# A change to a kernel

A Trainium2 kernel in raw Bass. Each change is traced through the code before it is run; then its result is given, and at the end why.

## The inputs

From the reference program:

~~~python
kernel_name = 'mk_decoder_preln_d2_seqx_r8_4de48b'
~~~

The reference program's inputs, by name, type and shape:

~~~text
x: float32 [64, 64, 256]
ctx_512: float32 [64, 64, 64]
L0_attn_norm_scale: float32 [256]
L0_attn_in_proj_w: float32 [256, 1284]
L0_attn_conv_weight: float32 [4, 512]
L0_attn_conv_bias: float32 [512]
L0_attn_A_log: float32 [4]
L0_attn_dt_bias: float32 [4]
L0_attn_D: float32 [512]
L0_attn_out_proj_w: float32 [512, 256]
L0_xattn_Wq: float32 [2048, 256]
L0_xattn_w_kc_q: float32 [16, 128, 192]
L0_xattn_w_kc_kv: float32 [16, 128, 64]
L0_xattn_W_qr: float32 [16, 192, 64]
L0_xattn_W_kr: float32 [16, 64, 64]
L0_xattn_Wo: float32 [256, 2048]
L0_ffn_Wr: float32 [256, 7]
L0_ffn_br: float32 [7]
L0_ffn_gate_bias: float32 [7]
L0_ffn_Wup: float32 [7, 256, 256]
L0_ffn_bup: float32 [7, 256]
L0_ffn_Wgate: float32 [7, 256, 256]
L0_ffn_bgate: float32 [7, 256]
L0_ffn_Wdown: float32 [7, 256, 256]
L0_ffn_bdown: float32 [7, 256]
L0_ffn_Wsu: float32 [256, 256]
L0_ffn_bsu: float32 [256]
L0_ffn_Wsg: float32 [256, 256]
L0_ffn_bsg: float32 [256]
L0_ffn_Wsd: float32 [256, 256]
L0_ffn_bsd: float32 [256]
L1_attn_time_decay: float32 [256]
L1_attn_time_first: float32 [256]
L1_attn_time_mix_key: float32 [1, 1, 256]
L1_attn_time_mix_value: float32 [1, 1, 256]
L1_attn_time_mix_receptance: float32 [1, 1, 256]
L1_attn_Wk: float32 [256, 256]
L1_attn_Wv: float32 [256, 256]
L1_attn_Wr: float32 [256, 256]
L1_attn_Wo: float32 [256, 256]
L1_ffn_gate_w: float32 [64, 256]
L1_ffn_mask_up_w: float32 [8, 256, 8]
L1_ffn_gate_proj_w: float32 [8, 176, 256]
L1_ffn_up_proj_w: float32 [8, 176, 256]
L1_ffn_down_proj_w: float32 [8, 256, 176]
L1_ffn_inv_map: int32 [8, 8]
~~~

## The kernel

This version passes the check below. Parts that the changes do not touch are left out, as marked.

~~~python
from contextlib import ExitStack
import numpy as np
import concourse.bass as bass
from concourse import mybir
ALU = mybir.AluOpType
ACT = mybir.ActivationFunctionType
F32 = mybir.dt.float32
U32 = mybir.dt.uint32
I32 = mybir.dt.int32
AX = mybir.AxisListType.X
P = 128
NT = 32
# ... lines 13 to 16 left out
NPAIR = (27, 11)
NJ = 2 * sum(NPAIR)
# ... lines 19 to 22 left out
CONSTS = {"ident": 128, "tri": 64, "gt": 128, "cos": 64, "sin": 64, "mg": 8, "eid": 1,
# ... lines 24 to 112 left out
class Steps:
    def __init__(self, sems, names):
        self.sems, self.names = sems, names.split()
        self.count = [0] * len(sems)
    def at(self, n, name):
        return self.sems[n % len(self.sems)], n // len(self.sems) * len(self.names) + self.names.index(name) + 1
    def sig(self, n, name):
        sem, value = self.at(n, name)
        self.count[n % len(self.sems)] += 1
        assert self.count[n % len(self.sems)] == value, (n, name)
        return sem, 1
class Loads:
    def __init__(self, sem, each=1):
        self.sem, self.each = sem, each
    def sig(self):
        return self.sem, 16
    def at(self, n=0):
        return self.sem, 16 * self.each * (n + 1)
class Banks:
    def __init__(self, tensors, full, rings):
        self.tensors, self.full_s, self.rings = tensors, full, rings
        self.turn = {name: 0 for name in rings}
        self.uses = [0] * len(tensors)
        self.freed = [None] * len(tensors)
        self.place, self.before = {}, {}
    def take(self, ring, key, steps, n, name):
        banks = self.rings[ring]
        b = banks[self.turn[ring] % len(banks)]
        self.turn[ring] += 1
        self.place[key], self.before[key] = (b, self.uses[b]), self.freed[b]
        self.uses[b] += 1
        self.freed[b] = (steps, n, name)
        return self.tensors[b]
    def used(self, key):
        return self.before[key] is not None
    def empty(self, key):
        steps, n, name = self.before[key]
        return steps.at(n, name)
    def made(self, key):
        return self.full_s[self.place[key][0]], 1
    def full(self, key):
        b, k = self.place[key]
        return self.full_s[b], k + 1
    def of(self, key):
        return self.tensors[self.place[key][0]]
def weave(parts):
    at = [[start + turns[0], i] for i, (start, turns, _) in enumerate(parts)]
    piece = [0] * len(parts)
    while at:
        now = min(at)
        i = now[1]
        start, turns, program = parts[i]
        piece[i] += 1
        if next(program, "end") == "end":
            at.remove(now)
        else:
            now[0] = max(now[0], start + turns[min(piece[i], len(turns) - 1)])
def build(nc, t, out):
    ctx = ExitStack()
    with ctx:
        def sb(name, n, parts=P, dt=F32):
            return ctx.enter_context(nc.sbuf_tensor(name, [parts, n], dt))
        def sem(name):
            return ctx.enter_context(nc.semaphore(name))
        def steps(name, lanes, names):
            return Steps([sem(f"{name}_{i}") for i in range(lanes)], names)
        SB = {n: sb("c_" + n, w) for n, w in {**CONSTS, **PARAMS}.items()}
        EARLY = sb("EARLY", 2568 + 1024 + 2048 + 2048)
# ... lines 181 to 189 left out
        PR = sb("PR", 224)[:, :].rearrange("p (e t) -> p e t", e=7)
        pAB = sb("pAB", 64)[:, :].rearrange("p (a t) -> p a t", a=2)
        posi = sb("posi", 64, P, U32)[:, :].rearrange("p (a t) -> p a t", a=2)
        tei = sb("tei", 2 * NJ, P, I32)[:, :].rearrange("p (a t) -> p a t", a=2)
        BD = sb("BD", 7 * 256)
        bsd = sb("bsd", 256)
        hd = nc.dram_tensor("rows_by_token", (NT * P, 256), F32).ap()
        htd = nc.dram_tensor("columns_by_block", (NBLK, P, 512), F32).ap()
        hs_d = [nc.dram_tensor(f"rows_by_slot{p}", (2 * NPAIR[p] * P, 256), F32).ap() for p in range(2)]
        ys_d = [nc.dram_tensor(f"results_by_slot{p}", (2 * NPAIR[p] * P, 256), F32).ap() for p in range(2)]
        AR = [sb(f"arena{i}", 5680) for i in range(3)]
        small = [sb(f"small{i}", 400) for i in range(4)]
        bank = Banks([ctx.enter_context(nc.psum_tensor(f"ps{i}", [P, 512], F32)) for i in range(8)],
                     [sem(f"full{i}") for i in range(8)],
                     RINGS)
        ident = SB["ident"][:, :]
        w_in = EARLY[:, 0:2568].rearrange("p (k n) -> p k n", k=2)
        w_out = EARLY[:, 2568:3592].rearrange("p (k n) -> p k n", k=4)
        Aw = EARLY[:, 3592:5640].rearrange("p (k n) -> p k n", k=2)
        Bw = EARLY[:, 5640:7688].rearrange("p (h n) -> p h n", h=8)
        convw = SB["convw"][:, :].rearrange("p (f k) -> p f k", f=4)
        kvro = SB["w_kvro"][:, :].rearrange("p (m k n) -> p m k n", m=4, k=2)
        mix = SB["mix"][:, :].rearrange("p (m k) -> p m k", m=3)
        omx = om[:, :].rearrange("p (m k) -> p m k", m=3)
        td65v = td65[:, :].rearrange("p (k b s) -> p k b s", k=2, b=NB)
        tdn, tfn = acst[:, 16:18], SB["tdf"][:, 2:4]
# ... lines 216 to 226 left out
        class Lane:
            def __init__(self, arena, base=0, store=None):
                self.arena, self.base, self.store, self.top = arena, base, store, 0
# ... lines 230 to 239 left out
        l_x = [Loads(sem(f"l_x{n}")) for n in range(8)]
        l_ident, l_win = Loads(sem("l_ident")), Loads(sem("l_win"), 2)
        l_s1 = Loads(sem("l_s1"), 7)
        l_wout = Loads(sem("l_wout"))
        l_rope, l_mix, l_invt = Loads(sem("l_rope"), 2), Loads(sem("l_mix"), 2), Loads(sem("l_invt"))
        l_prod = [Loads(sem(f"l_prod{i}"), 6) for i in range(2)]
        l_bias = Loads(sem("l_bias"), 2)
        l_shared, l_tab = Loads(sem("l_shared"), 5), Loads(sem("l_tab"), 6)
        l_up, l_gate, l_down = (Loads(sem(f"l_{name}")) for name in ("up", "gate", "down"))
        l_clear = Loads(sem("l_clear"), 4)
        l_ffn, l_wd = Loads(sem("l_ffn"), 3), Loads(sem("l_wd"))
        v0 = steps("v0", 1, "half win0 win1 aneg om tdn tda tdb bd")
        a0 = steps("a0", 1, "alog tdf")
        g0 = steps("g0", 1, "z65 zrow neg")
# ... lines 254 to 271 left out
        s1v = steps("s1v", 2, "stat aggr var hl0 h0 hl1 h1 z az mz "
                    + " ".join(f"c{f}{d}" for f in range(4) for d in range(4)) + " dt la cbm m y0 y1 x0 x1")
        s1a = steps("s1a", 2, "hT ex ln s0 s1 g0 g1 bc xt0 xt1 E")
        s1g = steps("s1g", 2, "rs q2 q3 q4 rr xa gh0 gh1 yg0 yg1")
        def pe_s1(e, n):
# ... lines 277 to 281 left out
            for c in range(2):
                for i in range(TB):
                    m = e.transpose(ps[:, c * 256 + i * P:c * 256 + i * P + P], L.h[:, i, c * P:c * P + P], ident)
# ... lines 285 to 292 left out
            for i in range(TB):
                for c in range(2):
                    m = e.matmul(ps[:, 4 * i:4 * i + 4], L.hT[:, c, i * P:i * P + P], w_in[:, c, 1024:1028],
                                 start=c == 0, stop=c == 1, skip_group_check=True)
            m.then_inc(*bank.made(k("dt")))
            for name, c0, by, last in (("c0", 512, s1v, "c13"), ("c1", 768, s1v, "c33"), ("g0", 0, s1a, "g0"),
                                       ("g1", 256, s1a, "g1"), ("bc", 1028, s1a, "bc")):
                yield
                ps = bank.take("s1", k(name), by, n, last)
                if bank.used(k(name)):
                    e.wait_ge(*bank.empty(k(name)))
                for f in range(2):
                    for c in range(2):
                        m = e.matmul(ps[:, f * 256:f * 256 + 256], w_in[:, c, c0 + f * P:c0 + f * P + P], L.hT[:, c, :],
                                     start=c == 0, stop=c == 1, skip_group_check=True)
                m.then_inc(*bank.made(k(name)))
            def turned(i):
                ps = bank.take("s1", k(f"xt{i}"), s1a, n, f"xt{i}")
                e.wait_ge(*s1a.at(n, "s1"))
                if bank.used(k(f"xt{i}")):
                    e.wait_ge(*bank.empty(k(f"xt{i}")))
                for f in range(4):
                    m = e.transpose(ps[:, f * P:f * P + P], L.sT[:, f, i * P:i * P + P], ident)
                m.then_inc(*bank.made(k(f"xt{i}")))
            yield
            turned(0)
# ... lines 319 to 323 left out
            for i in range(TB):
                for b in range(2):
                    ts = slice(i * P + 64 * b, i * P + 64 * b + 64)
                    m = e.matmul(ps[64 * b:64 * b + 64, 64 * i:64 * i + 64], L.BC[:, 0, ts], L.BC[:, 1, ts], start=True,
                                 stop=True, skip_group_check=True)
            m.then_inc(*bank.made(k("cb")))
            yield
            turned(1)
# ... lines 332 to 336 left out
            e.matmul(ps[:, :], SB["gt"][:, :], L.Gh.rearrange("p t f n -> p (t f n)"), start=True, stop=True,
                     skip_group_check=True).then_inc(*bank.made(k("L")))
# ... lines 339 to 345 left out
            for f in range(4):
                for i in range(TB):
                    for d in range(2):
                        for b in range(2):
                            rows, cols, c0 = slice(64 * b, 64 * b + 64), slice(64 * d, 64 * d + 64), i * 256 + f * 64
                            m = e.matmul(ys[b][cols, c0:c0 + 64], L.xt[rows, i, f, cols], L.Gh[rows, i, f, :], start=True,
                                         stop=True, skip_group_check=True)
                            if f == 3 and i == 1 and d == 1:
                                m.then_inc(*bank.made(k(f"y{b}")))
            for i in range(TB):
# ... lines 356 to 362 left out
                for f in range(4):
                    m = e.matmul(ps[:, 0:256], L.xt[:, i, f, :], w_out[:, f, :], start=f == 0, stop=f == 3,
                                 skip_group_check=True)
# ... lines 366 to 376 left out
        def dve_s1(e, n):
# ... lines 378 to 403 left out
            for g in range(2):
                e.wait_ge(*bank.full(k(f"c{g}")))
                for f in (2 * g, 2 * g + 1):
                    src = bank.of(k(f"c{g}"))[:, f % 2 * 256:f % 2 * 256 + 256]
                    s3 = src.rearrange("p (b s) -> p b s", b=NB)
                    c3 = L.cv[:, f, :].rearrange("p (b s) -> p b s", b=NB)
                    e.tensor_scalar(L.cv[:, f, :], src, convw[:, f, 3:4], SB["convb"][:, f:f + 1], ALU.mult,
# ... lines 411 to 455 left out
        def act_s1(e, n):
            L, k = s1[n % 2], lambda g: ("s1", n, g)
            e.wait_ge(*bank.full(k("T")))
            e.activation(L.hT[:, :, :], bank.of(k("T"))[:, :].rearrange("p (k n) -> p k n", k=2),
                         ACT.Copy).then_inc(*s1a.sig(n, "hT"))
# ... lines 461 to 477 left out
            e.activation(L.BC[:, :, :], bank.of(k("bc"))[:, :].rearrange("p (f n) -> p f n", f=2),
                         ACT.Copy).then_inc(*s1a.sig(n, "bc"))
            for i in range(TB):
# ... lines 481 to 483 left out
                e.activation(L.xt[:, i, :, :], bank.of(k(f"xt{i}"))[:, :].rearrange("p (f n) -> p f n", f=4),
                             ACT.Copy).then_inc(*s1a.sig(n, f"xt{i}"))
# ... lines 486 to 489 left out
        def pool_s1(e, n):
            L, k, t0 = s1[n % 2], lambda g: ("s1", n, g), n * TB
            e.wait_ge(*s1v.at(n, "var"))
            if n == 0:
                e.wait_ge(*v0.at(0, "half"))
# ... lines 495 to 514 left out
            for h in range(2):
                yield
                e.wait_ge(*s1v.at(n, f"y{h}"))
                if h == 0:
                    e.wait_ge(*s1a.at(n, "g1"))
# ... lines 520 to 525 left out
        for base in (AR[2], BIG):
# ... lines 527 to 533 left out
            L.g1 = at.cut(2 * 4 * 64, 96).rearrange("p (c h d) -> p c h d", c=2, h=4)
            L.g2 = at.cut(4 * 64).rearrange("p (h d) -> p h d", h=4)
            pr.append(L)
        prv = steps("prv", 2, "g1 g2 B")
        pra = steps("pra", 2, "A")
        def sp_prod(e, n):
# ... lines 540 to 543 left out
            for dst, src in ((L.wqr, t["wqr"][:, hs, :]), (L.wkr, t["wkr"][:, hs, :]), (L.wkcq, t["wkcq"][:, :, hs, :]),
                             (L.wq, t["wq"][:, hs, :]), (L.wkc, t["wkc"][:, hs, :]), (L.wo, t["wo"][:, hs, :])):
                e.dma_start(dst, src).then_inc(*l_prod[n % 2].sig())
            yield
        def pe_prod(e, n):
            L, k = pr[n % 2], lambda g: ("prod", n, g)
            ps = bank.take("s2", k("g1"), prv, n, "g1")
            e.wait_ge(*l_prod[n % 2].at(n // 2))
            if bank.used(k("g1")):
                e.wait_ge(*bank.empty(k("g1")))
            for c in range(2):
                for h in range(4):
                    m = e.matmul(ps[0:96, (4 * c + h) * 64:(4 * c + h) * 64 + 64], L.wqr[:, h, c * 96:c * 96 + 96],
                                 L.wkr[:, h, :], start=True, stop=True, skip_group_check=True)
            m.then_inc(*bank.made(k("g1")))
# ... lines 559 to 562 left out
            for q in range(2):
                for e2 in range(2):
                    m = e.matmul(ps[64 * e2:64 * e2 + 64, q * 256:q * 256 + 256], L.wkc[:, 2 * q + e2, :],
                                 L.wo[:, 2 * q + e2, :], start=True, stop=True, skip_group_check=True)
# ... lines 567 to 569 left out
            e.wait_ge(*prv.at(n, "g1"))
            if bank.used(k("g2")):
                e.wait_ge(*bank.empty(k("g2")))
            for h in range(4):
                for c in range(2):
                    m = e.matmul(ps[:, h * 64:h * 64 + 64], L.wkcq[:, c, h, :], L.g1[:, c, h, :], start=c == 0,
                                 stop=c == 1, skip_group_check=True)
# ... lines 577 to 582 left out
            for c in range(2):
                for h in range(4):
                    m = e.matmul(ps[:, (4 * c + h) * 64:(4 * c + h) * 64 + 64], L.wq[:, h, c * P:c * P + P], L.g2[:, h, :],
                                 start=True, stop=True, skip_group_check=True)
            m.then_inc(*bank.made(k("A")))
        def dve_prod(e, n):
            L, k = pr[n % 2], lambda g: ("prod", n, g)
            e.wait_ge(*bank.full(k("g1")))
            e.tensor_copy(L.g1[:, :, :, :], bank.of(k("g1"))[0:96, :].rearrange("p (c h d) -> p c h d", c=2, h=4)
                          ).then_inc(*prv.sig(n, "g1"))
# ... lines 593 to 600 left out
        def act_prod(e, n):
            e.wait_ge(*bank.full(("prod", n, "A")))
            e.activation(Aw[:, :, n * 256:n * 256 + 256], bank.of(("prod", n, "A"))[:, :].rearrange("p (k n) -> p k n", k=2),
                         ACT.Copy).then_inc(*pra.sig(n, "A"))
            yield
        s2 = []
        for i, base in enumerate((AR[2], BIG)):
# ... lines 608 to 610 left out
            L.BD, L.BDT = (L.cut(512).rearrange("p (b d) -> p b d", b=NB) for _ in range(2))
# ... lines 612 to 619 left out
        s2v = steps("s2v", 2, "stat aggr var nm kv mx00 sb00 mx01 sb01 sm00 rc00 sm01 rc01 mx10 sb10 mx11 sb11 sm10 rc10 "
                              "sm11 rc11 x0 x1")
        s2a = steps("s2a", 2, "h hT kT q0 q1 q2 q3 ex00 ex01 pt00 pt01 ex10 ex11 cx00 cx01 pt10 pt11 cx10 cx11")
        s2g = steps("s2g", 2, "zb rs mr rope np00 np01 np10 np11")
        l_ctx = [Loads(sem(f"l_ctx{i}"), 2) for i in range(2)]
# ... lines 625 to 635 left out
        def pe_s2(e, n):
# ... lines 637 to 641 left out
            for j in range(NB):
                m = e.transpose(ps[:, j * P:j * P + P], L.BD[:, j, :], ident)
# ... lines 644 to 649 left out
            for c in range(2):
                for i in range(TB):
                    m = e.transpose(ps[:, c * 256 + i * P:c * 256 + i * P + P], L.h[:, i, c * P:c * P + P], ident)
# ... lines 653 to 687 left out
            def turn(i, g):
                ps = bank.take("s2", k(f"t{i}{g}"), s2a, n, f"pt{i}{g}")
                if g == 0:
                    e.wait_ge(*s2g.at(n, f"np{i}1"))
                if bank.used(k(f"t{i}{g}")):
                    e.wait_ge(*bank.empty(k(f"t{i}{g}")))
                for q in range(4):
                    m = e.transpose(ps[:, q * P:q * P + P], L.Pm[:, 4 * g + q, :], ident)
                m.then_inc(*bank.made(k(f"t{i}{g}")))
# ... lines 697 to 713 left out
            def project(i):
# ... lines 715 to 718 left out
                for q in range(8):
                    m = e.matmul(ps[:, 0:256], L.qT[:, q, i * P:i * P + P], Bw[:, q, :], start=q == 0, stop=q == 7,
                                 skip_group_check=True)
# ... lines 722 to 744 left out
        def dve_s2(e, n):
# ... lines 746 to 753 left out
            for e2 in range(2):
                rows = slice(64 * e2, 64 * e2 + 64)
                m = e.tensor_tensor(L.BD[rows, :, rows], L.R1[rows, :, :], L.R2[rows, :, :], ALU.add)
            m.then_inc(*s2v.sig(n, "kv"))
            def shift(i, a):
                src = bank.of(k(f"sc{i}{a}"))[:, :].rearrange("p (h l) -> p h l", h=8)
                m8 = L.mx[i][:, 8 * a:8 * a + 8]
                e.wait_ge(*bank.full(k(f"sc{i}{a}")))
                e.tensor_reduce(m8, src, AX, ALU.max).then_inc(*s2v.sig(n, f"mx{i}{a}"))
# ... lines 763 to 765 left out
                e.tensor_tensor(L.Pm[:, :, 64 * a:64 * a + 64], src, m8.unsqueeze(2).broadcast_to([P, 8, 64]),
# ... lines 767 to 809 left out
        def act_s2(e, n):
# ... lines 811 to 814 left out
            e.activation(L.hT[:, :, :], bank.of(k("T"))[:, :].rearrange("p (k n) -> p k n", k=2),
                         ACT.Copy).then_inc(*s2a.sig(n, "hT"))
            yield
            e.wait_ge(*bank.full(k("kT")))
            e.activation(L.BDT[:, :, :], bank.of(k("kT"))[:, :].rearrange("p (b n) -> p b n", b=NB),
                         ACT.Copy).then_inc(*s2a.sig(n, "kT"))
            for g in range(4):
                yield
                e.wait_ge(*bank.full(k(f"q{g}")))
                e.activation(L.qT[:, 2 * g:2 * g + 2, :], bank.of(k(f"q{g}"))[:, :].rearrange("p (f n) -> p f n", f=2),
                             ACT.Copy).then_inc(*s2a.sig(n, f"q{g}"))
# ... lines 826 to 829 left out
            def turned(i, g):
                e.wait_ge(*bank.full(k(f"t{i}{g}")))
                e.activation(L.PT[:, 4 * g:4 * g + 4, :], bank.of(k(f"t{i}{g}"))[:, :].rearrange("p (h n) -> p h n", h=4),
                             ACT.Copy).then_inc(*s2a.sig(n, f"pt{i}{g}"))
            def attended(i):
                for a in range(2):
                    e.wait_ge(*bank.full(k(f"pv{i}{a}")))
                    e.activation(L.qT[:, 4 * a:4 * a + 4, i * P:i * P + P].rearrange("p h (b n) -> p h b n", b=2),
                                 bank.of(k(f"pv{i}{a}"))[:, :].rearrange("p (b h n) -> p h b n", b=2, h=4),
                                 ACT.Copy).then_inc(*s2a.sig(n, f"cx{i}{a}"))
# ... lines 840 to 844 left out
            turned(0, 0)
            yield
            turned(0, 1)
# ... lines 848 to 854 left out
            turned(1, 0)
            yield
            turned(1, 1)
            yield
            attended(1)
        def pool_s2(e, n):
# ... lines 861 to 866 left out
            e.memset(L.BD[:, :, :], 0.0).then_inc(*s2g.sig(n, "zb"))
# ... lines 868 to 886 left out
        L3.hT = L3.cut(512).rearrange("p (k n) -> p k n", k=2)
# ... lines 888 to 890 left out
        L3.gl, L3.W, L3.W2, L3.t8, L3.ms, L3.t2, L3.gm, L3.mx, L3.sum = (r3(w) for w in (7, 13, 13, 8, 7, 7, 7, 1, 1))
        s3v = steps("s3v", 1, "stat aggr var nm gl W t80 mr0 t81 mr1 ms MS t2 gm0 gm1 mx gs sm rc pr")
        s3a = steps("s3a", 1, "h hT ex")
        s3g = steps("s3g", 1, "zw rs mr")
        l_rows, l_cols = Loads(sem("l_rows")), Loads(sem("l_cols"))
# ... lines 896 to 903 left out
        def pe_s3(e, n):
# ... lines 905 to 909 left out
            for c in range(2):
                for i in range(TB):
                    m = e.transpose(ps[:, c * 256 + i * P:c * 256 + i * P + P], L3.h[:, i, c * P:c * P + P], ident)
# ... lines 913 to 919 left out
            for i in range(TB):
                for c in range(2):
                    m = e.matmul(ps[:, 8 * i:8 * i + 7], L3.hT[:, c, i * P:i * P + P], moe_r[:, c, :], start=c == 0,
                                 stop=c == 1, skip_group_check=True)
            m.then_inc(*bank.made(k("r")))
        def dve_s3(e, n):
# ... lines 926 to 942 left out
            e.tensor_tensor(L.W[:, :, 0:7], L.gl[:, :, :], bc("gb"), ALU.add).then_inc(*sig("W"))
            e.wait_ge(*at("W"))
            for i in range(TB):
                e.max(L.t8[:, i, :], L.W[:, i, :]).then_inc(*sig(f"t8{i}"))
                e.wait_ge(*at(f"t8{i}"))
                e.match_replace(L.W2[:, i, :], L.t8[:, i, :], L.W[:, i, :], -3.3e38).then_inc(*sig(f"mr{i}"))
            e.wait_ge(*at("mr1"))
            e.tensor_tensor(L.ms[:, :, :], L.W2[:, :, 0:7], L.W[:, :, 0:7], ALU.not_equal).then_inc(*sig("ms"))
# ... lines 951 to 969 left out
        def act_s3(e, n):
# ... lines 971 to 978 left out
            e.activation(L3.hT[:, :, :], bank.of(k("T"))[:, :].rearrange("p (k n) -> p k n", k=2),
                         ACT.Copy).then_inc(*s3a.sig(n, "hT"))
# ... lines 981 to 983 left out
        def pool_s3(e, n):
            if n >= 1:
                e.wait_ge(*s3v.at(n - 1, "pr"))
            e.memset(L3.W[:, :, 7:13], 3.0e38).then_inc(*s3g.sig(n, "zw"))
            pool_rs(e, s3v, s3g, L3, n)
            yield
        class Part:
            def __init__(self, p, first, last, pairs, turns):
                self.p, self.first, self.last, self.pairs = p, first, last, pairs
                self.t0, self.t1 = TB * first, TB * last
                self.w, self.J = self.t1 - self.t0, 2 * pairs
                self.j0 = turns
                self.routed = s3v.at(last - 1, "pr")
        parts = [Part(0, 0, CUT, NPAIR[0], 0), Part(1, CUT, NBLK, NPAIR[1], 2 * NPAIR[0])]
        tb_steps = ("tot scan cp exc n n127 ni nk kp E base0 base le te tmin tei0 ts te_ok pos posb t1a t1b mxa "
                    "t2a mxb pos0 is1 is2 mxb1 pos1 t1c pA t2c pB")
        tbv = [steps(f"tbv{p}", 1, tb_steps) for p in range(2)]
        tbg = [steps(f"tbg{p}", 1, "ones zeros") for p in range(2)]
# ... lines 1002 to 1004 left out
        for A in parts:
# ... lines 1006 to 1014 left out
        def pool_tables(e, p):
            A = parts[p]
# ... lines 1017 to 1022 left out
        def pe_tables(e, p):
            A, key = parts[p], ("tables", p)
            ps = bank.take("s3", key, tbv[p], 0, "pos")
            e.wait_ge(*A.routed)
            e.wait_ge(*l_tab.at())
            e.wait_ge(*bank.empty(key))
            for c0, name in ((0, "lt"), (256, "one")):
                m = e.matmul(ps[:, c0:c0 + 7 * A.w].rearrange("p (e t) -> p e t", e=7), SB[name][:, :], MS[:, :, A.t0:A.t1],
                             start=True, stop=True, skip_group_check=True)
            m.then_inc(*bank.made(key))
            yield
        def dve_tables(e, p):
            A = parts[p]
# ... lines 1036 to 1076 left out
            e.tensor_copy(tei[:, 0, A.j0:A.j0 + A.J], te).then_inc(*sig("tei0"))
# ... lines 1078 to 1080 left out
            e.tensor_copy(tei[:, 1, A.j0:A.j0 + A.J], te).then_inc(*sig("te_ok"))
# ... lines 1082 to 1110 left out
        l_back, l_scat = [Loads(sem(f"l_back{i}")) for i in range(2)], [Loads(sem(f"l_scat{i}"), 4) for i in range(2)]
# ... lines 1112 to 1118 left out
        def pool_scatter(e, n):
# ... lines 1120 to 1124 left out
            for i in range(TB):
                for a in range(2):
                    idx = bass.IndirectOffsetOnAxis(ap=posi[:, a, TB * n + i:TB * n + i + 1], axis=0)
# ... lines 1128 to 1134 left out
        shv = steps("shv", 2, "zr x")
        sha = steps("sha", 2, "u zz")
        l_sh = [Loads(sem(f"l_sh{i}")) for i in range(2)]
# ... lines 1138 to 1146 left out
        def pe_shared(e, n):
# ... lines 1148 to 1151 left out
            for f in range(2):
                for c in range(2):
                    m = e.matmul(ps[:, f * 256:f * 256 + 256], UP[:, c, f * P:f * P + P], L.hT[:, c, :], start=c == 0,
                                 stop=c == 1, skip_group_check=True)
# ... lines 1156 to 1160 left out
            for f in range(2):
                for c in range(2):
                    m = e.matmul(ps[:, f * 256:f * 256 + 256], UG[:, c, f * P:f * P + P], L.u[:, c, :], start=c == 0,
                                 stop=c == 1, skip_group_check=True)
# ... lines 1165 to 1169 left out
            for i in range(TB):
                for c in range(2):
                    m = e.matmul(ps[:, i * 256:i * 256 + 256], L.zz[:, c, i * P:i * P + P], UD[:, c, :], start=c == 0,
                                 stop=c == 1, skip_group_check=True)
# ... lines 1174 to 1192 left out
                m = e.activation(L.zz[:, f, :], bank.of(k("g"))[:, f * 256:f * 256 + 256], ACT.Silu,
                                 bias=moe_b[:, 1, 7, f:f + 1])
            m.then_inc(*sha.sig(n, "zz"))
        class Experts:
            def __init__(self, A, spots):
                self.A, self.lanes, self.name = A, [], f"ex{A.p}"
                for arena, at in spots:
                    L = Lane(arena, at)
                    L.h, L.hT = (L.cut(512).rearrange("p (q c) -> p q c", q=2) for _ in range(2))
                    L.W = [L.cut(1024)] + [L.cut(1024) if at + 3072 <= 5680 else staged[:, :]]
# ... lines 1203 to 1210 stand in the diff
                for i in range(self.k):
                    e.wait_ge(*self.l_out[i].at((self.A.pairs - 1 - i) // self.k))
            def rows(self, d, n):
                return d[self.A.p][2 * n * P:2 * n * P + 2 * P, :].rearrange("(q p) c -> p q c", q=2)
        exs = [Experts(parts[0], ((AR[0], 1536), (AR[1], 1536), (AR[2], 0))),
               Experts(parts[1], ((AR[2], 0), (AR[2], 3072)))]
        pe_reg, act_reg, dve_reg = {}, {}, {}
        def sp_experts(e, n, p):
            ex = exs[p]
            L = ex.lanes[n % ex.k]
            if n == 0:
                for i in range(2):
                    e.wait_ge(*l_scat[i].at((ex.A.last - 1 - (1 - i)) // 2))
            if n >= ex.k:
                e.wait_ge(*ex.l_out[n % ex.k].at(n // ex.k - 1))
            elif p == 0:
                e.wait_ge(*(s1v.at(NBLK - 2 + n, "x1") if n < 2 else s2v.at(NBLK - 2, "x1")))
            elif n == 0:
# ... lines 1229 to 1264 stand in the diff
            for q in range(2):
                j = ex.A.j0 + 2 * n + q
# ... lines 1267 to 1281 stand in the diff
            if n == 0:
                e.wait_ge(*tbv[p].at(0, "te_ok"))
            if n == 0 and p == 0:
                e.wait_ge(*l_up.at())
                e.wait_ge(*l_gate.at())
# ... lines 1287 to 1293 stand in the diff
                j = ex.A.j0 + 2 * n + q
                dve_reg[j] = e.value_load(tei[0:1, 0, j:j + 1], min_val=0, max_val=1536)
# ... lines 1296 to 1320 stand in the diff
            for q in range(2):
# ... lines 1322 to 1333 stand in the diff
        p4 = lambda a: a.rearrange("p (k b s) -> p k b s", k=2, b=NB)
        L4.h = L4.cut(512).rearrange("p (t c) -> p t c", t=TB)
        L4.flat = {}
        for name in ("H", "K", "MX", "E1", "E2", "GV"):
            L4.flat[name] = L4.cut(2 * NB * 65)
        L4.H, L4.K, L4.MX, L4.E1, L4.E2, L4.GV = (p4(L4.flat[name]) for name in ("H", "K", "MX", "E1", "E2", "GV"))
        L4.mx = [p4(L4.cut(512)) for _ in range(3)]
        L4.Vv = p4(L4.cut(512))
        L4.C = L4.mx[1]
        L4.D = L4.h.rearrange("p k (b s) -> p k b s", b=NB)
        L4.ya, L4.yb = (L4.mx[j].rearrange("p k b s -> p (k b s)") for j in (1, 2))
        s4v = steps("s4v", 1, "y00 y01 y10 y11 stat aggr var nm mix0 mix1 mix2 MX e1 c d den num d1 o1 d2 d3 rec oo x")
        s4a = steps("s4a", 1, "h hT K V ee1 R ee2 e2 e1")
        s4g = steps("s4g", 1, "zz rs mr t0 t1 t2 E2 C gv o2 o3")
        l_comb = Loads(sem("l_comb"), 4)
        pv, cu = slice(0, 64), slice(1, 65)
        def pe_s4(e, n):
# ... lines 1351 to 1354 left out
            for c in range(2):
                for i in range(TB):
                    m = e.transpose(ps[:, c * 256 + i * P:c * 256 + i * P + P], L.h[:, i, c * P:c * P + P], ident)
            m.then_inc(*bank.made(k("T")))
            for j, last in enumerate(("K", "V", "R")):
                yield
                ps = bank.take("s5", k(f"p{j}"), s4a, n, last)
# ... lines 1362 to 1365 left out
                for f in range(2):
                    for c in range(2):
                        m = e.matmul(ps[:, f * 256:f * 256 + 256], kvro[:, j, c, f * P:f * P + P], L.mx[j][:, c, :, :],
                                     start=c == 0, stop=c == 1, skip_group_check=True)
# ... lines 1370 to 1375 left out
            for i in range(TB):
                for c in range(2):
                    m = e.matmul(ps[:, i * 256:i * 256 + 256], oT[:, c, i * P:i * P + P], kvro[:, 3, c, :], start=c == 0,
                                 stop=c == 1, skip_group_check=True)
            m.then_inc(*bank.made(k("o")))
        def dve_s4(e, n):
# ... lines 1382 to 1406 left out
            if n == 0:
                e.wait_ge(*g0.at(0, "neg"))
# ... lines 1409 to 1433 left out
            e.tensor_tensor(L.mx[2][:, :, :, :], L.C[:, :, :, :], L.H[:, :, :, pv], ALU.mult).then_inc(*sig("d1"))
            e.wait_ge(*at("num"))
            e.tensor_tensor(L.C[:, :, :, :], L.C[:, :, :, :], L.MX[:, :, :, pv], ALU.mult).then_inc(*sig("o1"))
            e.wait_ge(*at("d1"))
# ... lines 1438 to 1450 left out
        def act_s4(e, n):
# ... lines 1452 to 1458 left out
            e.activation(L.H[:, :, :, cu], quad("T"), ACT.Copy).then_inc(*sig("hT"))
            yield
            e.wait_ge(*bank.full(k("p0")))
            e.activation(L.K[:, :, :, cu], quad("p0"), ACT.Copy).then_inc(*sig("K"))
            yield
            e.wait_ge(*bank.full(k("p1")))
            e.activation(L.Vv[:, :, :, :], quad("p1"), ACT.Copy).then_inc(*sig("V"))
# ... lines 1466 to 1478 left out
        def pool_s4(e, n):
            L, t0 = L4, n * TB
            sig = lambda name: s4g.sig(n, name)
            if n == 0:
                exs[0].stored(e)
                e.wait_ge(*shv.at(NBLK - 2, "x"))
                e.wait_ge(*tbv[1].at(0, "pB"))
                e.wait_ge(*g0.at(0, "neg"))
            else:
                e.wait_ge(*s4v.at(n - 1, "x"))
            if n == CUT:
                exs[1].stored(e)
            for i in range(TB):
                for a, y in enumerate((L.ya, L.yb)):
                    idx = bass.IndirectOffsetOnAxis(ap=posi[:, a, t0 + i:t0 + i + 1], axis=0)
# ... lines 1494 to 1536 left out
        s5v = steps("s5v", 1, "stat aggr var hn m00 m01 m02 m03 m10 m11 m12 m13 rc0 O0 rc1 O1")
        s5a = steps("s5a", 1, "qa0 qa1 qb0 e00 e01 e02 e03 qb1 ot0 e10 e11 e12 e13 ot1")
        s5g = steps("s5g", 1, "zq rs xa0 xa1")
        l_c5 = Loads(sem("l_c5"), 2)
        def sp_s5(e, n):
            if n:
                e.wait_ge(*bank.full(("s5", n - 1, "pv1")))
            else:
                e.wait_ge(*shv.at(NBLK - 1, "x"))
                e.wait_ge(*exs[0].l_out[1].at((NPAIR[0] - 2) // 4))
# ... lines 1547 to 1549 left out
        def pe_s5(e, n):
            L, k = L5, lambda g: ("s5", n, g)
            def turn(i, name, by, step, last):
                ps = bank.take("s5", k(f"{name}{i}"), s5a, n, last)
                e.wait_ge(*by.at(n, step))
                e.wait_ge(*bank.empty(k(f"{name}{i}")))
                for g in quads:
                    m = e.transpose(ps[:, g * P:g * P + P], L.hq[:, i, g, :, :].rearrange("p k c -> p (k c)"), ident)
                m.then_inc(*bank.made(k(f"{name}{i}")))
            def peaks(i):
# ... lines 1560 to 1565 left out
                for g in quads:
                    for b2 in range(2):
                        for q in quads:
                            rows = slice(32 * q, 32 * q + 32)
                            m = e.matmul(bank.of(k(f"s{i}{q}"))[64 * b2:64 * b2 + 64, g * P:g * P + P],
                                         L.QT[rows, i, g, 64 * b2:64 * b2 + 64], L.KA[rows, 2 * i + b2, :], start=True,
                                         stop=True, skip_group_check=True)
                            if g == 3 and b2 == 1:
                                m.then_inc(*bank.made(k(f"s{i}{q}")))
            def scores(i):
# ... lines 1576 to 1579 left out
                for b2 in range(2):
                    for q in quads:
                        rows = slice(32 * q, 32 * q + 32)
                        m = e.matmul(bank.of(k(f"w{i}{q}"))[:, b2 * 256:b2 * 256 + 256], L.KA[rows, 2 * i + b2, :],
                                     L.QT[rows, i, :, 64 * b2:64 * b2 + 64], start=True, stop=True, skip_group_check=True)
                        if b2 == 1:
                            m.then_inc(*bank.made(k(f"w{i}{q}")))
            def attend(i):
# ... lines 1588 to 1590 left out
                for b2 in range(2):
                    for q in quads:
                        m = e.matmul(ps[32 * q:32 * q + 32, b2 * 256:b2 * 256 + 256], L.BV[:, 2 * i + b2, q, :],
                                     L.PT[:, q, b2, :, :], start=True, stop=True, skip_group_check=True)
                m.then_inc(*bank.made(k(f"pv{i}")))
            def back(i):
# ... lines 1597 to 1599 left out
                for g in quads:
                    m = e.transpose(ps[:, g * P:g * P + P], L.OT[i][:, g * P:g * P + P], ident)
                m.then_inc(*bank.made(k(f"o{i}")))
            e.wait_ge(*s5g.at(n, "zq"))
            turn(0, "T", s5v, "hn", "qa0")
            yield
            turn(1, "T", s5v, "hn", "qa1")
# ... lines 1607 to 1609 left out
            turn(0, "M", s5v, "m03", "qb0")
# ... lines 1611 to 1615 left out
            turn(1, "M", s5v, "m13", "qb1")
# ... lines 1617 to 1654 left out
        def act_s5(e, n):
            L, k = L5, lambda g: ("s5", n, g)
            sig = lambda name: s5a.sig(n, name)
            def turned(i, name, step):
                e.wait_ge(*bank.full(k(f"{name}{i}")))
                e.activation(L.QT[:, i, :, :], bank.of(k(f"{name}{i}"))[:, :].rearrange("p (g n) -> p g n", g=4),
                             ACT.Copy).then_inc(*sig(step))
# ... lines 1662 to 1670 left out
            def attended(i):
                e.wait_ge(*bank.full(k(f"pv{i}")))
                e.activation(L.OT[i].rearrange("p (g b n) -> p b g n", g=4, b=2),
                             bank.of(k(f"pv{i}"))[:, :].rearrange("p (b g n) -> p b g n", b=2, g=4),
                             ACT.Copy).then_inc(*sig(f"ot{i}"))
            for i in range(TB):
                if n:
                    e.wait_ge(*s5g.at(n - 1, f"xa{i}"))
                turned(i, "T", f"qa{i}")
                yield
            turned(0, "M", "qb0")
# ... lines 1682 to 1684 left out
            turned(1, "M", "qb1")
# ... lines 1686 to 1691 left out
        def pool_s5(e, n):
# ... lines 1693 to 1697 left out
            else:
                e.wait_ge(*shv.at(NBLK - 1, "x"))
                e.wait_ge(*exs[0].l_out[1].at((NPAIR[0] - 2) // 4))
# ... lines 1701 to 1709 left out
        ffv = steps("ffv", 1, "f0 f1 f2 f3 pm " + " ".join(f"mg{g}" for g in range(8)))
        def sp_ffn(e):
# ... lines 1712 to 1714 left out
            for dst, src in ((WG, t["wg"].rearrange("p (k n) -> p k n", k=2)), (MW, t["mw"].rearrange("p (k n) -> p k n", k=2)),
                             (GW, t["gw"].rearrange("p (k n) -> p k n", k=2))):
                e.dma_start(dst, src).then_inc(*l_ffn.sig())
            yield
            exs[1].stored(e)
            e.dma_start(WD, t["wd"].rearrange("p (k n) -> p k n", k=11)).then_inc(*l_wd.sig())
            yield
        def pe_ffn(e):
            for g in range(8):
                ps = bank.take("s6", ("ffn", g), ffv, 0, f"mg{g}")
                if g == 0:
                    e.wait_ge(*l_ffn.at())
                    exs[1].stored(e)
                e.wait_ge(*bank.empty(("ffn", g)))
                for c in range(2):
                    m = e.matmul(ps[:, 0:352], MW[:, c, :], WG[:, c, g * 352:g * 352 + 352], start=c == 0, stop=c == 1,
                                 skip_group_check=True)
                m.then_inc(*bank.made(("ffn", g)))
                yield
        def dve_ffn(e):
# ... lines 1735 to 1750 left out
            for g in range(8):
                yield
                if g == 0:
                    exs[1].stored(e)
# ... lines 1755 to 1775 left out
        s6v = steps("s6v", 2, "stat aggr var nm mx sb sm rc pn t80 mr0 t81 mr1 we weT gs nz fl fm fs fsum frc so soT "
                    + " ".join(" ".join(f"ag{i}{g}" for g in range(8)) + f" x{i}" for i in range(TB)))
        s6a = steps("s6a", 2, "h hT ex fe " + " ".join(" ".join(f"sg{i}{g}" for g in range(8))
# ... lines 1779 to 1781 left out
        l_res = Loads(sem("l_res"), NT)
        def pe_s6(e, n):
# ... lines 1784 to 1815 left out
            for i in range(TB):
                m = e.matmul(ps[:, 64 * i:64 * i + 64], L.soT[:, i * P:i * P + P], PM, start=True, stop=True,
                             skip_group_check=True)
# ... lines 1819 to 1826 left out
            for i in range(TB):
                ts = slice(i * P, i * P + P)
                for b in range(2):
# ... lines 1830 to 1836 left out
                    for q in range(4):
                        rows, ps = slice(32 * q, 32 * q + 32), bank.of(k(f"u{i}{4 * b + q}"))
                        e.matmul(ps[:, 0:352], L.soT[rows, ts], MG[rows, b, :], start=True, stop=False,
                                 skip_group_check=True)
# ... lines 1841 to 1868 left out
        def dve_s6(e, n):
# ... lines 1870 to 1878 left out
            src = bank.of(k("r"))[:, 0:128].rearrange("p (t n) -> p t n", t=TB)
            e.wait_ge(*bank.full(k("r")))
            e.tensor_reduce(L.mx, src, AX, ALU.max).then_inc(*sig("mx"))
            e.wait_ge(*at("mx"))
            e.tensor_tensor(L.sc[:, :, :], src, L.mx.unsqueeze(2).broadcast_to([P, TB, 64]), ALU.subtract).then_inc(*sig("sb"))
# ... lines 1884 to 1947 left out
        def act_s6(e, n):
# ... lines 1949 to 1955 left out
            e.activation(L.hT[:, :, :], bank.of(k("T"))[:, :].rearrange("p (k n) -> p k n", k=2), ACT.Copy).then_inc(*sig("hT"))
# ... lines 1957 to 1962 left out
            for i in range(TB):
# ... lines 1964 to 1970 left out
                for c in range(3):
# ... lines 1972 to 1974 left out
                    if i and c == 0:
                        e.wait_ge(*bank.full(k("d0")))
                    e.activation(L.AT[:, 4 * c:4 * c + w, :], bank.of(k(f"at{i}{c}"))[:, 0:w * P].rearrange(
                        "p (k n) -> p k n", k=w), ACT.Copy).then_inc(*sig(f"at{i}{c}"))
# ... lines 1979 to 1993 left out
        def sp_first(e):
            for load, names in ((l_ident, ("ident",)), (l_win, ("w_in", "nscale")),
                                (l_s1, ("convw", "convb", "dskip", "alog", "dtb", "tri", "gt")), (l_wout, ("w_out",)),
                                (l_rope, ("cos", "sin")), (l_mix, ("mix", "tdf"))):
                for name in names:
                    dst = {"w_in": EARLY[:, 0:2568], "w_out": EARLY[:, 2568:3592]}.get(name)
                    e.dma_start(SB[name][:, :] if dst is None else dst, t[name]).then_inc(*load.sig())
            yield
        def sp_moe(e):
            for dst, src in ((SHARED, t["moe_s"]), (moe_r, t["moe_r"]), (moe_b, t["moe_b"]),
                             (SB["rb"][:, :], t["rb"]), (SB["gb"][:, :], t["gb"])):
                e.dma_start(dst, src).then_inc(*l_shared.sig())
# ... lines 2006 to 2009 left out
            for dst, name in ((BD, "bdn"), (bsd, "bsd")):
                e.dma_start(dst[:, :], t[name]).then_inc(*l_bias.sig())
            e.dma_start(ROUTED[:, 2, :, :], t["moe_w"][:, 0, :, :]).then_inc(*l_up.sig())
            yield
            e.wait_ge(*g0.at(0, "zrow"))
# ... lines 2015 to 2029 left out
        def dve_first(e):
            at = lambda name: v0.at(0, name)
            sig = lambda name: v0.sig(0, name)
            e.memset(mhalf[:, :], -0.5).then_inc(*sig("half"))
# ... lines 2034 to 2044 left out
            e.wait_ge(*g0.at(0, "z65"))
# ... lines 2046 to 2058 left out
        def pool_first(e):
            e.memset(td65[:, :], 0.0).then_inc(*g0.sig(0, "z65"))
            e.memset(zrow[:, :], 0.0).then_inc(*g0.sig(0, "zrow"))
            yield
            e.wait_ge(*v0.at(0, "tdb"))
            e.memset(td65v[:, :, :, 0:1], NEG).then_inc(*g0.sig(0, "neg"))
# ... lines 2065 to 2214 left out
~~~

## The check

Each version is built for the chip and then run in the instruction-level simulator with its race detector on. The run must end, and the outputs must be finite and agree with the reference within bounds. A version can fail by a data race, a semaphore race, a deadlock, NaN or inf, wrong values, a read of memory that it has not written, or a refusal by the build. The simulator fills memory that was never written with NaN and refuses most reads of bytes that still belong to an earlier tile.

## Change 1, to the kernel above

~~~diff
--- before.py
+++ after.py
@@ -1203,8 +1203,8 @@
                     L.z, L.uT = L.hT, L.h
                     self.lanes.append(L)
                 k = self.k = len(spots)
-                self.v = steps(f"exv{A.p}", k, "w z d")
-                self.a = steps(f"exa{A.p}", k, "hT uT g")
+                self.v = steps(f"exv{A.p}", k, "w0 w1 z0 z1 d0 d1")
+                self.a = steps(f"exa{A.p}", k, "hT0 hT1 uT0 uT1 g0 g1")
                 self.l_in = [Loads(sem(f"l_in{A.p}{i}")) for i in range(k)]
                 self.l_out = [Loads(sem(f"l_out{A.p}{i}")) for i in range(k)]
             def stored(self, e):
@@ -1229,36 +1229,39 @@
                 e.wait_ge(*exs[0].l_out[2].at((NPAIR[0] - 1 - 2) // 3))
             e.dma_start(L.h[:, :, :], ex.rows(hs_d, n)).then_inc(*ex.l_in[n % ex.k].sig())
             yield
-            e.wait_ge(*ex.v.at(n, "d"))
+            e.wait_ge(*ex.v.at(n, "d1"))
             e.dma_start(ex.rows(ys_d, n), L.h[:, :, :]).then_inc(*ex.l_out[n % ex.k].sig())
         def pe_experts(e, n, p):
             ex = exs[p]
             L, k = ex.lanes[n % ex.k], lambda g: (ex.name, n, g)
-            def turn(src, name, by, last):
-                ps = bank.take(ex.name, k(name), ex.a, n, last)
-                e.wait_ge(*by)
-                e.wait_ge(*bank.empty(k(name)))
-                for q in range(2):
+            def turned(q):
+                ps = bank.take(ex.name, k(f"hT{q}"), ex.a, n, f"hT{q}")
+                if q == 0:
+                    e.wait_ge(*ex.l_in[n % ex.k].at(n // ex.k))
+                e.wait_ge(*bank.empty(k(f"hT{q}")))
+                for c in range(2):
+                    m = e.transpose(ps[:, c * P:c * P + P], L.h[:, q, c * P:c * P + P], ident)
+                m.then_inc(*bank.made(k(f"hT{q}")))
+            def transposed(src, name, by, a, q):
+                ps = bank.take(ex.name, k(f"{name}{q}"), ex.a, n, f"{name}{q}")
+                if a == 0:
+                    e.wait_ge(*ex.v.at(n, f"w{q}"))
+                e.wait_ge(*ex.a.at(n, f"{by}{q}"))
+                e.wait_ge(*bank.empty(k(f"{name}{q}")))
+                for f in range(2):
                     for c in range(2):
-                        m = e.transpose(ps[:, q * 256 + c * P:q * 256 + c * P + P], src[:, q, c * P:c * P + P], ident)
-                m.then_inc(*bank.made(k(name)))
-            def transposed(src, name, by, a):
-                ps = bank.take(ex.name, k(name), ex.a, n, name)
-                e.wait_ge(*by)
-                e.wait_ge(*bank.empty(k(name)))
-                for q in range(2):
-                    for f in range(2):
-                        for c in range(2):
-                            w = a * 512 + c * 256 + f * P
-                            m = e.matmul(ps[:, q * 256 + f * P:q * 256 + f * P + P], L.W[q][:, w:w + P],
-                                         src[:, q, c * P:c * P + P], start=c == 0, stop=c == 1, skip_group_check=True)
-                m.then_inc(*bank.made(k(name)))
-            turn(L.h, "hT", ex.l_in[n % ex.k].at(n // ex.k), "hT")
-            yield
-            e.wait_ge(*ex.v.at(n, "w"))
-            transposed(L.hT, "uT", ex.a.at(n, "hT"), 0)
-            yield
-            transposed(L.uT, "g", ex.a.at(n, "uT"), 1)
+                        w = a * 512 + c * 256 + f * P
+                        m = e.matmul(ps[:, f * P:f * P + P], L.W[q][:, w:w + P], src[:, q, c * P:c * P + P], start=c == 0,
+                                     stop=c == 1, skip_group_check=True)
+                m.then_inc(*bank.made(k(f"{name}{q}")))
+            turned(0)
+            turned(1)
+            yield
+            transposed(L.hT, "uT", "hT", 0, 0)
+            transposed(L.hT, "uT", "hT", 0, 1)
+            yield
+            transposed(L.uT, "g", "uT", 1, 0)
+            transposed(L.uT, "g", "uT", 1, 1)
             yield
             if n == 0:
                 e.wait_ge(*tbv[p].at(0, "te_ok"))
@@ -1267,15 +1270,15 @@
                 pe_reg[j] = e.value_load(tei[0:1, 0, j:j + 1], min_val=0, max_val=1536)
             if n == 0 and p == 0:
                 e.wait_ge(*l_down.at())
-            ps = bank.take(ex.name, k("d"), ex.v, n, "d")
-            e.wait_ge(*ex.v.at(n, "z"))
-            e.wait_ge(*bank.empty(k("d")))
             for q in range(2):
+                ps = bank.take(ex.name, k(f"d{q}"), ex.v, n, f"d{q}")
+                e.wait_ge(*ex.v.at(n, f"z{q}"))
+                e.wait_ge(*bank.empty(k(f"d{q}")))
                 for c in range(2):
-                    m = e.matmul(ps[:, q * 256:q * 256 + 256], L.z[:, q, c * P:c * P + P],
+                    m = e.matmul(ps[:, 0:256], L.z[:, q, c * P:c * P + P],
                                  BIG[:, bass.ds(pe_reg[ex.A.j0 + 2 * n + q] + (3584 + c * 1792), 256)], start=c == 0,
                                  stop=c == 1, skip_group_check=True)
-            m.then_inc(*bank.made(k("d")))
+                m.then_inc(*bank.made(k(f"d{q}")))
         def dve_experts(e, n, p):
             ex = exs[p]
             L, k = ex.lanes[n % ex.k], lambda g: (ex.name, n, g)
@@ -1287,7 +1290,7 @@
             if n < ex.k and p == 0:
                 e.wait_ge(*(s1v.at(NBLK - 2 + n, "x1") if n < 2 else s2v.at(NBLK - 2, "x1")))
             if n < ex.k and p == 1:
-                e.wait_ge(*exs[0].v.at(NPAIR[0] - 1, "d"))
+                e.wait_ge(*exs[0].v.at(NPAIR[0] - 1, "d1"))
                 for i in range(2):
                     e.wait_ge(*l_scat[i].at((NBLK - 1 - (1 - i)) // 2))
             for q in range(2):
@@ -1296,25 +1299,25 @@
                 for a, from_ in ((0, 2), (1, 0)):
                     m = e.tensor_copy(L.W[q][:, a * 512:a * 512 + 512].rearrange("p (c n) -> p c n", c=2),
                                       ROUTED[:, from_, :, bass.ds(dve_reg[j], 256)])
-            m.then_inc(*ex.v.sig(n, "w"))
-            yield
-            e.wait_ge(*ex.a.at(n, "g"))
-            e.tensor_tensor(L.z[:, :, :], L.z[:, :, :], L.uT[:, :, :], ALU.mult).then_inc(*ex.v.sig(n, "z"))
+                m.then_inc(*ex.v.sig(n, f"w{q}"))
+            yield
+            for q in range(2):
+                e.wait_ge(*ex.a.at(n, f"g{q}"))
+                e.tensor_tensor(L.z[:, q, :], L.z[:, q, :], L.uT[:, q, :], ALU.mult).then_inc(*ex.v.sig(n, f"z{q}"))
             yield
             if n == 0 and p == 0:
                 e.wait_ge(*v0.at(0, "bd"))
-            e.wait_ge(*bank.full(k("d")))
             for q in range(2):
-                m = e.tensor_tensor(L.h[:, q, :], bank.of(k("d"))[:, q * 256:q * 256 + 256],
-                                    BD[:, bass.ds(dve_reg[ex.A.j0 + 2 * n + q], 256)], ALU.add)
-            m.then_inc(*ex.v.sig(n, "d"))
+                e.wait_ge(*bank.full(k(f"d{q}")))
+                e.tensor_tensor(L.h[:, q, :], bank.of(k(f"d{q}"))[:, 0:256],
+                                BD[:, bass.ds(dve_reg[ex.A.j0 + 2 * n + q], 256)], ALU.add).then_inc(*ex.v.sig(n, f"d{q}"))
             yield
         def act_experts(e, n, p):
             ex = exs[p]
             L, k = ex.lanes[n % ex.k], lambda g: (ex.name, n, g)
-            e.wait_ge(*bank.full(k("hT")))
-            e.activation(L.hT[:, :, :], bank.of(k("hT"))[:, :].rearrange("p (q c) -> p q c", q=2),
-                         ACT.Copy).then_inc(*ex.a.sig(n, "hT"))
+            for q in range(2):
+                e.wait_ge(*bank.full(k(f"hT{q}")))
+                e.activation(L.hT[:, q, :], bank.of(k(f"hT{q}"))[:, 0:256], ACT.Copy).then_inc(*ex.a.sig(n, f"hT{q}"))
             yield
             if n == 0:
                 e.wait_ge(*tbv[p].at(0, "te_ok"))
@@ -1322,12 +1325,12 @@
                 j = ex.A.j0 + 2 * n + q
                 act_reg[j] = e.value_load(tei[0:1, 1, j:j + 1], min_val=0, max_val=12)
             for name, dst, out_, func, b0 in (("uT", L.uT, "uT", ACT.Identity, 12288), ("g", L.z, "g", ACT.Silu, 12304)):
-                e.wait_ge(*bank.full(k(name)))
                 for q in range(2):
+                    e.wait_ge(*bank.full(k(f"{name}{q}")))
                     for c in range(2):
-                        m = e.activation(dst[:, q, c * P:c * P + P], bank.of(k(name))[:, q * 256 + c * P:q * 256 + c * P + P],
+                        m = e.activation(dst[:, q, c * P:c * P + P], bank.of(k(f"{name}{q}"))[:, c * P:c * P + P],
                                          func, bias=BIG[:, bass.ds(act_reg[ex.A.j0 + 2 * n + q] + (b0 + c), 1)])
-                m.then_inc(*ex.a.sig(n, out_))
+                    m.then_inc(*ex.a.sig(n, f"{out_}{q}"))
                 yield
         L4 = Lane(AR[0], 0, small[0])
         L4.norm()
~~~

### Trace

1. The hunks in order.
 - Step lists: `exv` becomes "w0 w1 z0 z1 d0 d1", `exa` becomes "hT0 hT1 uT0 uT1 g0 g1"; six counts per turn instead of three.
 - `sp_experts`: the store waits on "d1".
 - `pe_experts`: `turned(q)` and `transposed(..., q)` take one PSUM bank per q and use columns 0:256; waits are w{q}, hT{q}, uT{q}.
 - PE down product: a take, a z{q} wait and a signal per q.
 - `dve_experts`: the part 1 wait reads "d1"; w, z and d are signalled per q.
 - `act_experts`: waits, reads and signals per q.

2. Step counts. `sig` asserts that signals arrive in list order on each lane. Part 0 has k=3. DVE issues w0, w1, z0, z1, d0, d1: counts 1 to 6 for n=0, 7 to 12 for n=3, and for n=26 (lane 2, turn 8) 49 to 54. ACT runs `for name` outside `for q`: hT0, hT1, uT0, uT1, g0, g1, which is the list order. Part 1 has k=2; n=10 is lane 0, turn 5, counts 31 to 36. Does any printed user still name "w", "z" or "d"? `exs[0].v.at(NPAIR[0] - 1, "d1")` and the SP wait are renamed, and `stored` uses only `l_out`. Unprinted users cannot be checked. Printed names agree.

3. Bank shape. Each `turned` fills `ps[:, c * P:c * P + P]`, c=0,1, so columns 0:256 of a [P,512] fp32 bank, 1 KiB. ACT reads `[:, 0:256]` into `L.hT[:, q, :]`, also 256 wide. `transposed` writes f*P and ACT reads c*P with bias b0+c, so all columns are matched. The down product writes 0:256 and DVE reads 0:256. Every read byte is written, and the legal engines are used: PE writes PSUM, ACT and DVE read it, one PSUM input per DVE add.

4. Accumulation. Could `start` of one group clear another's bits? Within one take, f=0 runs c=0 start, c=1 stop, and only then does f=1 start. The Trainium skill, on PSUM, states that `first_mm` clears bits, not data, over the bank; f=0 is complete by then, so its data stays. q no longer shares a bank. Values survive.

5. Waits for `hT`. Only q=0 waits on `l_in`. The second transposes follow on the same PE queue, so the wait at q=0 stands before them; the DMA loads all of `L.h` in one transfer with a count of 16. For n=3 the wait is l_in value 32. Covered.

6. Aliases, with `L.z, L.uT = L.hT, L.h`. ACT writes uT0 over h[:, 0]. Does PE still read h[:, 0]? ACT waits full(uT0), signalled by a matmul behind the transposes hT0 and hT1; the skill's tensor engine page says matmuls start and complete in program order. So h is already read. ACT writes g0 into hT[:, 0]; its last reader is uT0's matmul, before g0's signal. uT1 reads hT[:, 1], which g0 does not touch. DVE writes h[:, 0] at d0: its readers are the g0 matmuls, ahead of d0 on PE, and DVE's z0 multiply, which PE awaited by z0 before d0. Nothing is overwritten early.

7. Waits for weights. `transposed` waits w{q} only when a == 0. g0 and g1 come after both uT products, so both w0 and w1 have been awaited on that queue. The w{q} signal sits on the second copy of q, after the a loop, and covers both halves. Rewriting W at n+k follows DVE's own d1 of n, which waited on d1's full, behind PE's g1. No gap remains.

8. z and the result. DVE's z0 waits g0 on the lane's ACT semaphore, value 5 at n=0, implying uT0 (3) too. PE d0 waits z0 (3), d1 waits z1 (4). DVE d0 waits full(d0). SP waits value 6, so the store reads both halves; the next load on the lane waits for `l_out`. A middle trip, n=13: lane 1, turn 4, z0 is 27, z1 28, d1 30, all consistent.

9. Release and bank conflict. `take` records the freeing step as hT{q}, uT{q}, g{q} or d{q}, each signalled on the last reader of that bank: for uT and g the signal rides the c=1 activation of the same q. The next taker waits on that. So PE cannot write a bank ACT or DVE is reading. `empty` needs a previous user; the old code also called it without a test on this ring, and takes advance through the same banks in the same cyclic order, so first takes still hit the same set of banks, only sooner.

10. Deadlock through the ring. Eight takes per pair replace four, so a take now waits on a release half as many stages back. Within one pair, each release is by ACT or DVE upon a bank already full: even with two banks, uT0 needs hT0's copy, which needs only hT0's transposes. d1 could follow g1 likewise. Across woven pairs, the question is whether DVE's d{q} of one pair stands behind a z wait of a later pair whose g product PE issues after the blocked take. That rests on RINGS and the start and turn lists, which are not printed. No printed line shows such a cycle, but none excludes it.

11. Register loads. `pe_reg[j]` for both q is loaded before the down loop, `dve_reg` in the w loop, `act_reg` after hT; each before first use, with te_ok waits kept for n == 0. Closed.

12. Weighing. All printed counts, aliases and releases agree. The riskiest new access is ACT writing uT0 over h[:, 0] while the second half is in flight; `e.wait_ge(*bank.full(k(f"{name}{q}")))` closes it, behind both transposes on PE. The remaining risk is a slot cycle in the shortened ring, or a renamed step used on an unprinted line. The forecast is a pass.

Verdict before the run: it passes the check (chance of passing: 77 in 100).

### Result

The version passed the check. It also gave the right result on a Trainium2 chip.

## Why change 1 passed

A near version failed with a data race:

~~~text
PsumBankConflict: PSUM bank conflict (core 0): Activation READ(ps3) and the earlier PE WRITE(ps3) both use PSUM bank 3, partitions 0-31, and nothing orders them: the earlier instruction is PE instruction #3792 and engine Activation is only synchronized with PE instructions through #3790.
Prior Instruction I-4859 :  PE Matmult out=[dt.float32@ps3_set+384:[[512, 128], [1, 128]]] in=[dt.float32@c_ident_set:[[128, 128], [1, 128]], dt.float32@arena0_set+1920:[[5680, 128], [1, 128]]] start_tensor_calc=True stop_tensor_calc=True is_transpose=True tile_size=(128, 128) tile_position=(0, 0)  update:S[full3]++1
[cut]
~~~

From that version to this one (the hunks that bear on the fault; 4 others are left out):

~~~diff
--- before.py
+++ after.py
@@ -130,7 +130,6 @@
         return self.sem, 16 * self.each * (n + 1)
 class Banks:
-    def __init__(self, tensors, full, half, rings):
-        self.tensors, self.full_s, self.half_s, self.rings = tensors, full, half, rings
-        self.halves, self.half_at = [0] * len(tensors), {}
+    def __init__(self, tensors, full, rings):
+        self.tensors, self.full_s, self.rings = tensors, full, rings
         self.turn = {name: 0 for name in rings}
         self.uses = [0] * len(tensors)
@@ -155,11 +154,4 @@
         b, k = self.place[key]
         return self.full_s[b], k + 1
-    def half_made(self, key):
-        b = self.place[key][0]
-        self.halves[b] += 1
-        self.half_at[key] = self.halves[b]
-        return self.half_s[b], 1
-    def half(self, key):
-        return self.half_s[self.place[key][0]], self.half_at[key]
     def of(self, key):
         return self.tensors[self.place[key][0]]
@@ -209,5 +201,5 @@
         small = [sb(f"small{i}", 400) for i in range(4)]
         bank = Banks([ctx.enter_context(nc.psum_tensor(f"ps{i}", [P, 512], F32)) for i in range(8)],
-                     [sem(f"full{i}") for i in range(8)], [sem(f"half{i}") for i in range(8)],
+                     [sem(f"full{i}") for i in range(8)],
                      RINGS)
         ident = SB["ident"][:, :]
@@ -1238,35 +1230,37 @@
             e.dma_start(L.h[:, :, :], ex.rows(hs_d, n)).then_inc(*ex.l_in[n % ex.k].sig())
             yield
-            e.wait_ge(*ex.v.at(n, "d"))
+            e.wait_ge(*ex.v.at(n, "d1"))
             e.dma_start(ex.rows(ys_d, n), L.h[:, :, :]).then_inc(*ex.l_out[n % ex.k].sig())
         def pe_experts(e, n, p):
             ex = exs[p]
             L, k = ex.lanes[n % ex.k], lambda g: (ex.name, n, g)
-            def turn(src, name, by, last):
-                ps = bank.take(ex.name, k(name), ex.a, n, last)
-                e.wait_ge(*by)
-                e.wait_ge(*bank.empty(k(name)))
-                for q in range(2):
+            def turned(q):
+                ps = bank.take(ex.name, k(f"hT{q}"), ex.a, n, f"hT{q}")
+                if q == 0:
+                    e.wait_ge(*ex.l_in[n % ex.k].at(n // ex.k))
+                e.wait_ge(*bank.empty(k(f"hT{q}")))
+                for c in range(2):
+                    m = e.transpose(ps[:, c * P:c * P + P], L.h[:, q, c * P:c * P + P], ident)
+                m.then_inc(*bank.made(k(f"hT{q}")))
+            def transposed(src, name, by, a, q):
+                ps = bank.take(ex.name, k(f"{name}{q}"), ex.a, n, f"{name}{q}")
+                if a == 0:
+                    e.wait_ge(*ex.v.at(n, f"w{q}"))
+                e.wait_ge(*ex.a.at(n, f"{by}{q}"))
+                e.wait_ge(*bank.empty(k(f"{name}{q}")))
+                for f in range(2):
                     for c in range(2):
-                        m = e.transpose(ps[:, q * 256 + c * P:q * 256 + c * P + P], src[:, q, c * P:c * P + P], ident)
-                    m.then_inc(*(bank.made(k(name)) if q else bank.half_made(k(name))))
-            def transposed(src, name, by, a):
-                ps = bank.take(ex.name, k(name), ex.a, n, f"{name}1")
-                e.wait_ge(*bank.empty(k(name)))
-                for q in range(2):
-                    if a == 0:
-                        e.wait_ge(*ex.v.at(n, f"w{q}"))
-                    e.wait_ge(*ex.a.at(n, f"{by}{q}"))
-                    for f in range(2):
-                        for c in range(2):
-                            w = a * 512 + c * 256 + f * P
-                            m = e.matmul(ps[:, q * 256 + f * P:q * 256 + f * P + P], L.W[q][:, w:w + P],
-                                         src[:, q, c * P:c * P + P], start=c == 0, stop=c == 1, skip_group_check=True)
-                    m.then_inc(*(bank.made(k(name)) if q else bank.half_made(k(name))))
-            turn(L.h, "hT", ex.l_in[n % ex.k].at(n // ex.k), "hT1")
-            yield
-            transposed(L.hT, "uT", "hT", 0)
-            yield
-            transposed(L.uT, "g", "uT", 1)
+                        w = a * 512 + c * 256 + f * P
+                        m = e.matmul(ps[:, f * P:f * P + P], L.W[q][:, w:w + P], src[:, q, c * P:c * P + P], start=c == 0,
+                                     stop=c == 1, skip_group_check=True)
+                m.then_inc(*bank.made(k(f"{name}{q}")))
+            turned(0)
+            turned(1)
+            yield
+            transposed(L.hT, "uT", "hT", 0, 0)
+            transposed(L.hT, "uT", "hT", 0, 1)
+            yield
+            transposed(L.uT, "g", "uT", 1, 0)
+            transposed(L.uT, "g", "uT", 1, 1)
             yield
             if n == 0:
@@ -1324,7 +1317,6 @@
             L, k = ex.lanes[n % ex.k], lambda g: (ex.name, n, g)
             for q in range(2):
-                e.wait_ge(*(bank.full(k("hT")) if q else bank.half(k("hT"))))
-                e.activation(L.hT[:, q, :], bank.of(k("hT"))[:, q * 256:q * 256 + 256],
-                             ACT.Copy).then_inc(*ex.a.sig(n, f"hT{q}"))
+                e.wait_ge(*bank.full(k(f"hT{q}")))
+                e.activation(L.hT[:, q, :], bank.of(k(f"hT{q}"))[:, 0:256], ACT.Copy).then_inc(*ex.a.sig(n, f"hT{q}"))
             yield
             if n == 0:
@@ -1335,7 +1327,7 @@
             for name, dst, out_, func, b0 in (("uT", L.uT, "uT", ACT.Identity, 12288), ("g", L.z, "g", ACT.Silu, 12304)):
                 for q in range(2):
-                    e.wait_ge(*(bank.full(k(name)) if q else bank.half(k(name))))
+                    e.wait_ge(*bank.full(k(f"{name}{q}")))
                     for c in range(2):
-                        m = e.activation(dst[:, q, c * P:c * P + P], bank.of(k(name))[:, q * 256 + c * P:q * 256 + c * P + P],
+                        m = e.activation(dst[:, q, c * P:c * P + P], bank.of(k(f"{name}{q}"))[:, c * P:c * P + P],
                                          func, bias=BIG[:, bass.ds(act_reg[ex.A.j0 + 2 * n + q] + (b0 + c), 1)])
                     m.then_inc(*ex.a.sig(n, f"{out_}{q}"))
~~~

The danger in signalling per q is that ACT starts on the q=0 result while PE still writes q=1. Each q now takes its own bank: `ps = bank.take(ex.name, k(f"hT{q}"), ex.a, n, f"hT{q}")`. ACT waits on `bank.full(k(f"hT{q}"))`, and a bank is taken again only after `bank.empty`, which awaits the step signalled by the bank's last reader. PE's writes to a bank are thus ordered both before and after its reads.

The near version shows what the separate takes prevent. It kept both halves in one bank and released q=0 through `half_made`. The message's PE write is at `ps3_set+384`, which is 256+128, the q=1, c=1 transpose, and it updates full3. Its source, arena0 at 1920, is 1536+256+128, so the lane is arena0. ACT was synchronized only through PE #3790, two instructions before #3792, which fits the q=0 `half` wait; the reader is likely the hT copy at q=0. Columns 0:256 and 384 onward are disjoint, but the message calls one bank and partitions 0-31 a conflict. The PSUM page states the same: guard by bank and quadrant, not by address. The starting kernel also shared the bank, but one `made` after both q protected it.

The near version on a chip: not run.

The trace in hindsight. The forecast was right. Steps 3 and 9 decide it: each q has its own bank, filled before ACT or DVE reads it and retaken only after its release. Step 12 names the `L.uT`/`h` alias as the riskiest access; that alias is sound, but the sharper risk, ACT reading one half of a bank while PE writes the other, is met by "q no longer shares a bank" in step 4 and by step 9, which concludes that PE cannot write a bank that ACT or DVE is reading. Steps 2 and 10 leave open unprinted users of the step names, and a cycle through the unprinted RINGS and start lists; the pass settles both for this build, and with them the unguarded `bank.empty` of step 9.

To carry over. When a result's signal is split per half so that a reader can start earlier, check that each half sits in its own PSUM bank: disjoint columns of one bank and quadrant still conflict between PE's write and ACT's read.
